# A change to a kernel

A Trainium2 kernel in raw Bass. Each change is traced through the code before it is run; then its result is given, and at the end why.

## The inputs

From the reference program:

~~~python
kernel_name = 'mk_xattn_seq_d4_seqx_r8_913f70'
~~~

The reference program's inputs, by name, type and shape:

~~~text
x: float32 [4, 512, 128]
ctx_2048: float32 [4, 77, 256]
mask_S_fk1: float32 [512]
mask_S_fk0: float32 [512]
L0_xattn_Wq: float32 [128, 1024]
L0_xattn_Wk: float32 [256, 1024]
L0_xattn_Wv: float32 [256, 1024]
L0_xattn_Wo: float32 [1024, 128]
L0_xattn_bo: float32 [128]
L0_xattn_token_indices_A: int32 [2]
L0_xattn_token_indices_B: int32 [2]
L1_xattn_wq: float32 [128, 128]
L1_xattn_wk: float32 [256, 32]
L1_xattn_wv: float32 [256, 32]
L1_xattn_wo: float32 [128, 128]
L1_xattn_norm_w: float32 [128]
L2_xattn_Wq: float32 [128, 1024]
L2_xattn_Wk: float32 [256, 1024]
L2_xattn_Wv: float32 [256, 1024]
L2_xattn_Wo: float32 [1024, 128]
L2_xattn_bo: float32 [128]
L2_xattn_token_indices_A: int32 [2]
L2_xattn_token_indices_B: int32 [2]
L3_xattn_Wq: float32 [128, 1024]
L3_xattn_Wk: float32 [256, 1024]
L3_xattn_Wv: float32 [256, 1024]
L3_xattn_Wo: float32 [1024, 128]
L3_xattn_bo: float32 [128]
L3_xattn_token_indices_A: int32 [2]
L3_xattn_token_indices_B: int32 [2]
~~~

## The kernel

This version passes the check below. Parts that the changes do not touch are left out, as marked.

~~~python
from contextlib import ExitStack
import concourse.bass as bass
from concourse import mybir
F32 = mybir.dt.float32
F32R = mybir.dt.float32r
I32 = mybir.dt.int32
ALU = mybir.AluOpType
ACT = mybir.ActivationFunctionType
AX = mybir.AxisListType
LAYERS = 4
BATCH, SEQ, C = 4, 512, 128
KEYS, CTX = 77, 256
HEADS, HDIM = 16, 64
INNER = HEADS * HDIM
P = 128
TILES = BATCH * SEQ // P
TPB = SEQ // P
HK = HEADS * KEYS
BK = BATCH * KEYS
# ... lines 20 to 30 stand in the diff
WRING = 5
# ... lines 32 to 39 stand in the diff
SPLIT = [piece for piece in PIECES if piece[1] != "wo"]
# ... lines 41 to 65 stand in the diff
            -1: only("w", l, 1, 2), 0: only("w", l, 3, 4), 1: only("w", l, 5, 6) if l else [],
            2: (only("w", l, 7) if l else []) + only("vw", l, 0), 3: only("vw", l, 1, 2), 4: only("vw", l, BATCH, 3)
            }.get(s, [])
SPLIT_AT = {-16: ("wk", 0), -15: ("wk", 1), -14: ("wk", 2), -13: ("wk", 3), -12: ("wq", 0), -9: ("wq", 1),
            -8: ("wv", 0), -7: ("wv", 1), -6: ("wv", 2), -5: ("wv", 3)}
def extras(t):
    steps = []
    for l in range(LAYERS):
        s = t - l * TILES
        if l >= 1 or s >= -3:
# ... lines 76 to 83 stand in the diff
LAST = LAYERS - 1
def outputs(t):
# ... lines 86 to 91 stand in the diff
        at = [(LAST, n) for n in {13: range(18, 22), 14: range(22, 24), 15: range(24, 28), 16: range(28, 32)}[s]]
    steps = []
    for l, n in at:
        each, part = divmod(n, len(out_parts(l)))
        steps.append([("out", l, n)])
        if part == len(out_parts(l)) - 1:
# ... lines 98 to 104 stand in the diff
        if l == LAST and n == 31:
# ... lines 106 to 117 stand in the diff
         + only("split", 0, ("wq", 0)) + only("k", 0, 1) + [("marks", 0, 0)] + only("m", 0, 0, 1) + only("split", 0, ("wq", 1))
         + only("k", 0, 2) + [("x", 0, 0)] + only("m", 0, 2, 3) + only("k", 0, 3) + only("m", 0, 4, 5)
         + only("split", 0, ("wv", 0)) + only("m", 0, 6, 7) + [("x", 0, 1)]
         + only("split", 0, ("wv", 1), ("wv", 2)) + [("x", 0, 2)] + only("split", 0, ("wv", 3)) + [("x", 0, 3)])
SCHEDULE = FIRST
for at_tile in range(-3, LAYERS * TILES + 1):
    SCHEDULE = SCHEDULE + step_of(at_tile)
COUNT = {}
for done in SCHEDULE:
    COUNT[done[0]] = COUNT.get(done[0], 0) + 1
# ... lines 128 to 142 stand in the diff
        free_banks.append(BANK[key])
        BEFORE[key] = LAST_USE.get(BANK[key])
        LAST_USE[BANK[key]] = key
        full += 1 if step[0] in ("k", "v") and step[1] == NORMED else BANKS[step[0]][i]
        FULL[key] = full
# ... lines 148 to 154 stand in the diff
    with ExitStack() as stack:
        def sb(name, shape, dt=F32):
            return stack.enter_context(nc.sbuf_tensor(name, shape, dt))
        def lent(name, shape, dt=F32):
            with nc.sbuf_tensor(name, shape, dt) as tensor:
                return tensor
        def sem(name):
# ... lines 162 to 175 stand in the diff
        sumsq = sb("sumsq", [P, TILES])
        msum = sb("msum", [P, TILES])
        inv = sb("inv", [P, TILES])
        ctx_sb = sb("ctx_sb", [KEYS, BATCH, CTX])
        ctx_hi = sb("ctx_hi", [P, KC, BK], F32R)
        ctx_lo = sb("ctx_lo", [P, KC, BK], F32R)
        w_sb = lent("w_sb", [P, WRING, PIECE])
# ... lines 183 to 193 stand in the diff
        mx = sb("mx", [P, RING, HEADS])
        tot = sb("tot", [P, RING, HEADS])
        rec = sb("rec", [P, RING, HEADS])
        pT = sb("pT", [P, 2, NCHUNK, SEQ])
        used = [0]
        def scratch(*shape):
# ... lines 200 to 202 left out
            at = used[0]
# ... lines 204 to 229 left out
        order = sb("order", [KEYS, LAYERS, KEYS])
        s_idx, s_const, s_ctx, s_x = sem("s_idx"), sem("s_const"), sem("s_ctx"), sem("s_x")
        s_load = [sem(f"s_load{i}") for i in range(WRING)]
        s_stored = sem("s_stored")
        s_zero, s_half, s_setup = sem("s_zero"), sem("s_half"), sem("s_setup")
        s_marked, s_cum_mm, s_order = sem("s_marked"), sem("s_cum_mm"), sem("s_order")
        s_sides, s_ind_mm, s_ind = sem("s_sides"), sem("s_ind_mm"), sem("s_ind")
# ... lines 237 to 242 stand in the diff
        s_out, s_resid = sem("s_out"), sem("s_resid")
        s_xsq, s_msum, s_inv = sem("s_xsq"), sem("s_msum"), sem("s_inv")
        out_dram = out.rearrange("b (t p) c -> p (b t) c", p=P)
        block = stack.enter_context(nc.Block())
        def by_head(ap):
            return ap.rearrange("p (h k) -> p h k", k=KEYS)
        def slot_banks(step, l, n, i=0):
            return BANK[step, l, n, i]
        def piece_slot(l, name, i):
            return PIECE_AT[l, name, i] % WRING
        def halves(w_part, l, name, i):
            at = w_part[:, piece_slot(l, name, i), 0:cols_of(l, name)]
            return at.rearrange("p (k n) -> p k n", k=KC)
        def by_pair(w_part, l, name, c):
            return w_part[:, piece_slot(l, name, c // 4), c % 4 * C:(c % 4 + 1) * C]
        def run(does):
            for name, l, n in SCHEDULE:
                if name in does:
                    does[name](l, n)
# ... lines 262 to 264 left out
        def place(l, b):
            return b if l % 2 else BATCH - 1 - b
# ... lines 267 to 272 left out
        def _(sp):
            sp.dma_start(idx_sb[:], idx).then_inc(s_idx, 16)
            sp.dma_start(vectors_sb[:], vectors).then_inc(s_const, 16)
            for n, (l, name, i) in enumerate(PIECES):
                if n >= WRING:
# ... lines 278 to 280 left out
                    sp.wait_ge(s_full, FULL[last])
                cols = cols_of(l, name)
                sp.dma_start(w_sb[:, n % WRING, 0:cols], w[n, :, 0:cols]).then_inc(s_load[n % WRING], 16)
                if n == WRING - 1:
                    for b in range(BATCH):
                        sp.dma_start(xT[:, b], x[b]).then_inc(s_x, 16)
            l = LAYERS - 1
            for g, (t, n) in enumerate(outs(l)):
                key = ("final", l, g, 0)
                if key in BY_DVE:
                    sp.wait_ge(s_dve, BY_DVE[key])
                else:
                    sp.wait_ge(s_act, BY_ACT[key])
                sp.dma_start(out_dram[:, t:t + n], out_sb[:, g].rearrange("p (t c) -> p t c", c=C)
                             ).then_inc(s_stored, 16)
            sp.wait_ge(s_stored, 16 * len(outs(l)))
        @block.tensor
# ... lines 298 to 304 stand in the diff
                    pe.wait_ge(s_dve, BY_DVE[before])
                elif before:
                    pe.wait_ge(s_act, BY_ACT[before])
                return slot_banks(step, l, n, i)
            def wait_split(l, name, i):
                piece = (l, name, i)
                if piece in SPLIT_BY_VECTOR:
                    pe.wait_ge(s_wlo_dve, SPLIT_BY_VECTOR.index(piece) + 1)
                else:
                    pe.wait_ge(s_wlo, len([p for p in SPLIT[:SPLIT.index(piece) + 1] if p not in SPLIT_BY_VECTOR]))
            pe.wait_ge(s_zero, 1)
# ... lines 316 to 319 left out
            nc.tensor.matmul(ps[0:KEYS, SETUP_BANK, LAYERS:2 * LAYERS], upto_sb, marked, start=True, stop=True).then_inc(s_cum_mm, 1)
# ... lines 321 to 325 left out
                                 start=True, stop=True).then_inc(s_ind_mm, 1)
            def turn_ctx(l, _):
                bank = take("ctx", l, 0)
                if l == 0:
                    pe.wait_ge(s_order, 1)
# ... lines 331 to 338 stand in the diff
            def context_product(bank, l, name, p, u):
                hi, lo = halves(w_hi, l, name, p), halves(w_lo, l, name, p)
                at = slice(u * P, (u + 1) * P)
                passes = [(part[:, kc, at], context[:, kc])
                          for kc in range(KC) for part, context in ((hi, ctx_hi), (hi, ctx_lo), (lo, ctx_hi))]
                for n, (part, context) in enumerate(passes):
                    mm = nc.tensor.matmul(ps[:, bank + u, 0:BK], part, context, start=(n == 0), stop=(n == len(passes) - 1))
                mm.then_inc(s_full, 1)
            def k(l, p):
                bank = take("k", l, p)
                wait_split(l, "wk", p)
                if p == 0:
                    pe.wait_ge(s_dve, BY_DVE["ctx", l, 0, 0])
                for u in range(1 if l == NORMED else 2):
                    context_product(bank, l, "wk", p, u)
            def v(l, p):
                bank = take("v", l, p)
                wait_split(l, "wv", p)
                for u in range(1 if l == NORMED else 2):
# ... lines 358 to 367 stand in the diff
                        mm = nc.tensor.matmul(ps[:, bank + i, 0:BK], q[rows], kT[rows, n], start=(step == 0), stop=(step == 2))
                        if step == 2:
                            mm.then_inc(s_full, 1)
            def w_(l, c):
                bank = take("w", l, c)
# ... lines 373 to 384 stand in the diff
                    flat = vwT[:, place(l, b)].rearrange("p h k -> p (h k)")
                    for c in range(8):
                        mm = nc.tensor.transpose(ps[:, bank + c // 4, c % 4 * P:(c % 4 + 1) * P],
                                                 flat[:, c * P:(c + 1) * P], ident_sb)
                        if c % 4 == 3:
                            mm.then_inc(s_full, 1)
                else:
                    for i in range(2 * BATCH):
                        at, rows = CHUNKS[8 + i % 2]
                        flat = vwT[:, place(l, i // 2)].rearrange("p h k -> p (h k)")
                        mm = nc.tensor.transpose(ps[0:rows, bank + i // 4, i % 4 * P:(i % 4 + 1) * P],
# ... lines 396 to 407 stand in the diff
                at_batch = l % 2 + place(l, b)
                flat_hi, flat_lo = (m_[:, at_batch].rearrange("p h k -> p (h k)") for m_ in (m_hi, m_lo))
                for bank, (at, n) in enumerate(SCORE_COLS):
                    for step, (x_, m_) in enumerate(((hi, flat_hi), (hi, flat_lo), (lo, flat_hi))):
                        mm = nc.tensor.matmul(ps[:, bank, 0:n], x_, m_[:, at:at + n], start=(step == 0), stop=(step == 2))
                mm.then_inc(s_scores, 1)
# ... lines 414 to 430 stand in the diff
                b, j = t // TPB, t % TPB
                if part == 0:
                    pe.wait_ge(s_act, max(BY_ACT["turn", l, t + tiles - 1, 1], BY_ACT["vw", l, b, 0]))
                    if nth("residual", l, g) >= 2:
                        pe.wait_ge(s_resid, nth("residual", l, g) - 1)
                if parts[part][1] == NCHUNK:
                    pe.wait_ge(s_act, BY_ACT["vw", l, BATCH, 0])
                for c in range(*parts[part]):
                    rows = CHUNKS[c][1]
                    mm = nc.tensor.matmul(ps[:, OUT_BANK, 0:tiles * P], vw[0:rows, b, c],
                                          pT[0:rows, b % 2, c, j * P:(j + tiles) * P],
                                          start=(c == 0), stop=(c == NCHUNK - 1))
                if part == len(parts) - 1:
                    mm.then_inc(s_out, 1)
            def sums(l, g):
                bank = take("sums", l, g)
                pe.wait_ge(s_xsq, g + 1)
                for j in range(TPB):
                    mm = nc.tensor.matmul(ps[:, bank, j:j + 1], xsq[:, j * P:(j + 1) * P], ones[:], start=True, stop=True)
                mm.then_inc(s_full, 1)
            def final(l, g):
                bank = take("final", l, g)
                pe.wait_ge(s_resid, nth("residual", l, g))
                b, cols = x_cols(l, g)
                for j in range(2):
                    mm = nc.tensor.transpose(ps[:, bank, j * P:(j + 1) * P],
# ... lines 457 to 463 stand in the diff
            act.dma_start(ctx_sb[:], ctx).then_inc(s_ctx, 16)
# ... lines 465 to 474 stand in the diff
                act.wait_ge(s_full, FULL["ctx", l, 0, 0])
                nc.scalar.copy(ctx_hi[:], ps[:, bank:bank + 2, 0:BK]).then_inc(s_act, 1)
# ... lines 477 to 484 stand in the diff
                n = 1 if l == NORMED else 2
                nc.scalar.copy(vT[:, 2 * p:2 * p + n], ps[:, bank:bank + n, 0:BK]).then_inc(s_act, 1)
            def two_heads(tensor, c):
                return tensor[:, :, 2 * c:2 * c + 2].rearrange("p b h k -> p h b k")
            def m(l, c):
                bank = slot_banks("m", l, c)
                act.wait_ge(s_full, FULL["m", l, c, 0])
                both = ps[:, bank:bank + 2, 0:BK].rearrange("p h (b k) -> p h b k", k=KEYS)
                nc.scalar.copy(two_heads(m_hi[:, places(l)], c), both).then_inc(s_act, 1)
            def w_(l, c):
                bank = slot_banks("w", l, c)
                act.wait_ge(s_full, FULL["w", l, c, 0])
                nc.scalar.copy(two_heads(vwT, c), ps[:, bank:bank + 2, 0:BK].rearrange("p h (b k) -> p h b k", k=KEYS)
                               ).then_inc(s_act, 1)
            def keep_vw(l, b):
# ... lines 500 to 506 stand in the diff
                    nc.scalar.copy(vw[:, :, 8], by_chunk[:, :, 0])
                    nc.scalar.copy(vw[0:LAST_ROWS, :, 9], by_chunk[0:LAST_ROWS, :, 1]).then_inc(s_act, 1)
            def keep_pT(l, t):
                b, j = t // TPB, t % TPB
                to = pT[:, b % 2, :, j * P:(j + 1) * P]
                bank = slot_banks("turn", l, t, 0)
                for i in range(2):
                    act.wait_ge(s_full, FULL["turn", l, t, 0] - 1 + i)
                    last = nc.scalar.copy(to[:, 4 * i:4 * i + 4], ps[:, bank + i].rearrange("p (c n) -> p c n", n=P))
# ... lines 516 to 521 stand in the diff
                act.wait_ge(s_shift, l * TILES + t + 1)
                if l == NORMED:
                    if t % TPB == 0:
                        act.wait_ge(s_inv, t // TPB + 1)
                    scale = inv[:, t:t + 1]
                else:
                    scale = HDIM ** -0.5
                nc.scalar.activation(prob[:, t % RING], prob[:, t % RING], ACT.Exp, scale=scale).then_inc(s_exp, 1)
            def first_x(_, b):
                act.wait_ge(s_x, 16 * BATCH)
# ... lines 532 to 542 stand in the diff
                nc.scalar.copy(sumsq[:, TPB * g:TPB * (g + 1)], ps[:, bank, 0:TPB]).then_inc(s_act, 1)
            def final(l, g):
                if ("final", l, g, 0) in BY_DVE:
                    return
                bank = slot_banks("final", l, g)
# ... lines 548 to 554 stand in the diff
            def chain(ins):
# ... lines 556 to 562 stand in the diff
                last = nc.vector.tensor_scalar(hit[:, side], idx_f, key_sb[:, side:side + 1], None, ALU.is_equal)
            chain(last)
            chain(nc.vector.tensor_tensor(hit[:, 0], hit[:, 0], hit[:, 1], ALU.max))
            nc.vector.tensor_tensor(in_b, hit[:, 0, :, 2], hit[:, 0, :, 3], ALU.max)
# ... lines 567 to 587 left out
            def marks(_, n):
# ... lines 589 to 593 left out
                for side, to in ((0, bias_a), (1, bias)):
                    last = nc.vector.tensor_tensor(to[:], side_bias[:, side].unsqueeze(1).unsqueeze(3).to_broadcast(wide),
                                                   in_place[:, :, side].unsqueeze(2).to_broadcast(wide), ALU.mult)
                last.then_inc(s_bias, 1)
                dve.wait_ge(s_bias, 1)
                nc.vector.tensor_tensor(bias[:], bias[:], bias_a[:], ALU.add).then_inc(s_bias, 1)
            def split_w(l, piece):
                if (l, *piece) not in SPLIT_BY_VECTOR:
                    return
                at, cols = PIECE_AT[(l, *piece)] % WRING, cols_of(l, piece[0])
                dve.wait_ge(s_whi, nth("split", l, piece))
                nc.vector.tensor_tensor(w_lo[:, at, 0:cols], w_sb[:, at, 0:cols], w_hi[:, at, 0:cols].bitcast(F32),
                                        ALU.subtract).then_inc(s_wlo_dve, 1)
            def turn_ctx(l, _):
                bank = slot_banks("ctx", l, 0)
                dve.wait_ge(s_act, BY_ACT["ctx", l, 0, 0])
# ... lines 610 to 620 stand in the diff
                both = ps[:, bank:bank + 2, 0:BK].rearrange("p h (b k) -> p h b k", k=KEYS)
                hi, lo = (m_[:, places(l), 2 * c:2 * c + 2].rearrange("p b h k -> p h b k") for m_ in (m_hi, m_lo))
                nc.vector.tensor_tensor(lo, both, hi.bitcast(F32), ALU.subtract).then_inc(s_dve, 1)
            def shift(l, t):
                n = l * TILES + t
                dve.wait_ge(s_scores, n + 1)
                by_heads = by_head(scores_ps)
                if l != NORMED:
# ... lines 629 to 631 left out
                    nc.vector.tensor_tensor(places, places, bias[:, l, t % TPB].unsqueeze(1).to_broadcast(
                        [P, HEADS, MARKED]), ALU.add).then_inc(s_biased, 1)
                    dve.wait_ge(s_biased, nth("shift", l, t) - (TILES if l > NORMED else 0))
                nc.vector.tensor_reduce(mx[:, t % RING], by_heads, AX.X, ALU.max).then_inc(s_max, 1)
# ... lines 636 to 654 left out
            def final(l, g):
# ... lines 656 to 658 left out
                dve.wait_ge(s_full, FULL["final", l, g, 0])
                nc.vector.tensor_copy(out_sb[:, g], ps[:, bank, 0:2 * C]).then_inc(s_dve, 1)
# ... lines 661 to 663 left out
        def _(pool):
# ... lines 665 to 668 left out
            def split_w(l, piece):
                if (l, *piece) in SPLIT_BY_VECTOR:
                    return
                at, cols = PIECE_AT[(l, *piece)] % WRING, cols_of(l, piece[0])
# ... lines 673 to 691 stand in the diff
                pool.wait_ge(s_act, BY_ACT["sums", l, g, 0])
                nc.gpsimd.tensor_scalar(msum[:, at], sumsq[:, at], NORMED_HDIM / C, NORMED_HDIM * NORM_EPS, ALU.mult, ALU.add
                                        ).then_inc(s_msum, 1)
                pool.wait_ge(s_msum, g + 1)
                nc.gpsimd.tensor_tensor(inv[:, at], msum[:, at], halfs[:, at], ALU.pow).then_inc(s_inv, 1)
            def normalise(l, t):
                pool.wait_ge(s_rec, l * TILES + t + 1)
# ... lines 699 to 742 stand in the diff
    bo = np.stack([a[name + "bo"] if name else np.zeros((C,), np.float32) for name in big], axis=1)
    none = np.full((2,), -1000, np.int32)
    rows = [np.concatenate([a[name + "token_indices_A"], a[name + "token_indices_B"]] if name else [none, none])
# ... lines 746 to 752 stand in the diff
    return d
def kernel(**inputs):
    import numpy as np
    import concourse.bacc as bacc
# ... lines 757 to 767 left out
~~~

## The check

Each version is built for the chip and then run in the instruction-level simulator with its race detector on. The run must end, and the outputs must be finite and agree with the reference within bounds. A version can fail by a data race, a semaphore race, a deadlock, NaN or inf, wrong values, a read of memory that it has not written, or a refusal by the build. The simulator fills memory that was never written with NaN and refuses most reads of bytes that still belong to an earlier tile.

## Change 1, to the kernel above

~~~diff
--- before.py
+++ after.py
@@ -20,11 +20,17 @@
 CHUNKS = [(c * P, min(P, HK - c * P)) for c in range((HK + P - 1) // P)]
 NCHUNK = len(CHUNKS)
 LAST_ROWS = CHUNKS[-1][1]
+GROUPS, GROUP_HEADS = 4, 4
+GK = GROUP_HEADS * KEYS
+REST = GK - 2 * P
+EVEN_CHUNKS, ODD_CHUNKS = (0, P), (REST, REST + P)
+NORMED_CHUNKS = ([(2 * GK * i + at, P) for i in range(2) for at in (*EVEN_CHUNKS, *(GK + at for at in ODD_CHUNKS))]
+                 + [(2 * GK * i + 2 * P, 2 * REST) for i in range(2)])
 KC = CTX // P
 PAIRS = INNER // P
 SUPPRESS = 20.0
 NORMED, NORM_EPS = 1, 1e-5
-NORMED_HDIM, NORMED_GROUPS = C // HEADS, 4
+NORMED_HDIM = C // HEADS
 RING = 4
 MARKED = 4
 PIECE = 512
@@ -32,8 +38,9 @@
 SCORE_COLS = [(0, 512), (512, 512), (1024, HK - 1024)]
 SETUP_BANK, OUT_BANK = 2, 7
 def pieces(l):
-    many = [0] if l == NORMED else [0, 1, 2, 3]
-    return ([("wk", i) for i in many] + [("wq", i) for i in range(2)] + [("wv", i) for i in many]
+    if l == NORMED:
+        return [("wk", 0), ("wv", 0)]
+    return ([("wk", i) for i in range(4)] + [("wq", i) for i in range(2)] + [("wv", i) for i in range(4)]
             + [("wo", i) for i in range(2)])
 PIECES = [(l, name, i) for l in range(LAYERS) for name, i in pieces(l)]
 PIECE_AT = {piece: n for n, piece in enumerate(PIECES)}
@@ -41,25 +48,28 @@
 SPLIT_BY_VECTOR = [(0, "wk", 1), (0, "wk", 3)]
 def cols_of(l, name):
     return 2 * P if l == NORMED and name in ("wk", "wv") else PIECE
-def k_pair(l, c):
-    return 0 if l == NORMED else c // 2
-def k_unit(l, c):
-    return 0 if l == NORMED else c
+def chunks(l):
+    return NORMED_CHUNKS if l == NORMED else CHUNKS
 def paired(l):
     return l == LAYERS - 1
 def outs(l):
     return [(t, 2) for t in range(0, TILES, 2)] if paired(l) else [(t, 4) for t in range(0, TILES, 4)]
 def out_parts(l):
+    if l == NORMED:
+        return [(0, NCHUNK)]
     at = [0, 2, 5, 7, 10] if paired(l) else [0, 1, 2, 3, 5, 6, 7, 8, 10]
     return list(zip(at, at[1:]))
 def only(name, l, *ns):
-    has = {"split": lambda n: n in pieces(l), "k": lambda n: n <= k_pair(l, PAIRS - 1), "v": lambda n: n <= k_pair(l, PAIRS - 1)}
+    has = {"split": lambda n: n in pieces(l)}
     return [(name, l, n) for n in ns if name not in has or has[name](n)]
 def products(l, s):
     if l == 0:
         first = {-3: only("v", l, 0, 1), -2: only("v", l, 2, 3), -1: only("w", l, 0, 1, 2, 3), 0: only("w", l, 4, 5, 6, 7)}
         if s <= 0:
             return first.get(s, [])
+    if l == NORMED:
+        return {-11: [("ctx", l, 0)], -10: [("k", l, 0)], -9: [("blocks", l, 0)], -4: [("v", l, 0)], -3: [("blocks", l, 1)],
+                -2: [("blocks", l, 2)], 1: [("vw", l, 0)], 2: [("vw", l, 1)], 3: [("vw", l, 2)], 4: [("vw", l, 3)]}.get(s, [])
     return {-11: [("ctx", l, 0)], -10: only("k", l, 0), -9: only("k", l, 1, 2), -8: only("m", l, 0, 1),
             -7: only("k", l, 3) + only("m", l, 2), -6: only("m", l, 3, 4), -5: only("m", l, 5, 6),
             -4: only("m", l, 7) + only("v", l, 0), -3: only("v", l, 1, 2), -2: only("v", l, 3) + only("w", l, 0),
@@ -76,8 +86,6 @@
             steps += products(l, s)
             if s in SPLIT_AT:
                 steps += only("split", l, SPLIT_AT[s])
-            if l == NORMED and SPLIT_AT.get(s + 1, ("", 0))[0] == "wq":
-                steps += [("scale", l, SPLIT_AT[s + 1])]
     return steps
 def tile(name, t):
     return [(name, t // TILES, t % TILES)] if 0 <= t < LAYERS * TILES else []
@@ -86,6 +94,13 @@
     if t < 4:
         return [], []
     l, s = divmod(t - 4, TILES)
+    if l == NORMED:
+        b = s // 4
+        if s % 4 == 0:
+            return [("o", l, b)], []
+        if s % 4 == 1:
+            return [("out", l, b), ("residual", l, b)], []
+        return [], [("newx", l, b)] if s % 4 == 2 else []
     at = [(l, 2 * s), (l, 2 * s + 1)]
     if t >= LAST * TILES + 13:
         s = t - LAST * TILES
@@ -98,7 +113,7 @@
             steps[-1] += [("residual", l, each)]
         if l < LAST and n >= 8 and part == 0:
             steps[-1] += [("newx", l, each - 1)]
-        if LAST >= l >= 1 and n == 0:
+        if l == LAST and n == 0:
             steps[-1] += [("newx", l - 1, BATCH - 1)]
         if l == LAST and n >= 4 and part == 2:
             steps[-1] += [("final", l, each - 1)]
@@ -106,12 +121,14 @@
             steps[-1] += [("final", l, each)]
         if l == NORMED - 1 and n >= 8 and part == 2:
             steps[-1] += [("sums", NORMED, each - 1)]
-        if l == NORMED and n == 2:
-            steps[-1] += [("sums", NORMED, BATCH - 1)]
     return steps[0], sum(steps[1:], [])
 def step_of(t):
     first, rest = outputs(t)
     steps = tile("scores", t + 3)
+    if t == NORMED * TILES + 4:
+        steps += [("newx", NORMED - 1, BATCH - 1), ("sums", NORMED, BATCH - 1)]
+    if t == 0:
+        steps += [("scale", NORMED, 0)]
     steps += tile("turn", t) + first + tile("shift", t + 3) + extras(t) + tile("exp", t + 3)
     return steps + tile("sum", t + 2) + rest
 FIRST = (only("split", 0, ("wk", 0), ("wk", 1), ("wk", 2)) + [("ctx", 0, 0)] + only("split", 0, ("wk", 3)) + only("k", 0, 0)
@@ -128,15 +145,18 @@
     COUNT[done] = COUNT[done[0]]
 def nth(name, l, n):
     return COUNT[name, l, n]
-SLOTS = {"ctx": 1, "k": 1, "m": 1, "v": 1, "w": 1, "vw": 1, "turn": 2, "sums": 1, "final": 1}
-BANKS = {"ctx": (2,), "k": (2,), "m": (2,), "v": (2,), "w": (2,), "vw": (2,), "turn": (2, 1), "sums": (1,), "final": (1,)}
-FREED_BY_DVE = ("ctx", "k", "m")
+SLOTS = {"ctx": 1, "k": 1, "m": 1, "v": 1, "w": 1, "vw": 1, "turn": 2, "newx": 1, "o": 1, "sums": 1, "final": 1}
+BANKS = {"ctx": (2,), "k": (2,), "m": (2,), "v": (2,), "w": (2,), "vw": (2,), "turn": (2, 1), "newx": (1,), "o": (1,),
+         "sums": (1,), "final": (1,)}
+FREED_BY_DVE = [("ctx", l) for l in range(LAYERS)] + [(name, l) for name in ("k", "m") for l in range(LAYERS) if l != NORMED]
 BANK, BEFORE, FULL, BY_ACT, BY_DVE, LAST_USE = {}, {}, {}, {}, {}, {}
 free_banks = [0, 3, 5]
 full = by_act = by_dve = 0
 for step in SCHEDULE:
     if step[0] == "scores" and 0 in free_banks:
         free_banks.remove(0)
+    if step[0] == "newx" and step[1] != NORMED - 1:
+        continue
     for i in range(SLOTS.get(step[0], 0)):
         key = (*step, i)
         BANK[key] = free_banks.pop(0)
@@ -148,7 +168,7 @@
         if not (step[0] == "final" and step[2] % 2):
             by_act += 1
             BY_ACT[key] = by_act
-        if step[0] in FREED_BY_DVE or step[0] == "final" and step[2] % 2:
+        if step[0:2] in FREED_BY_DVE or step[0] == "final" and step[2] % 2:
             by_dve += 1
             BY_DVE[key] = by_dve
 def build(nc, x, ctx, w, vectors, idx, ranks, out):
@@ -162,14 +182,19 @@
             return stack.enter_context(nc.semaphore(name))
         ps = stack.enter_context(nc.psum_tensor("ps", [P, 8, 512], F32))
         scores_ps = ps[:, 0:3].rearrange("p a n -> p (a n)")[:, 0:HK]
-        vectors_sb = sb("vectors_sb", [P, P + LAYERS + C + 2 * TPB])
-        ident_sb = vectors_sb[:, 0:P]
-        bo_sb = vectors_sb[:, P:P + LAYERS]
-        norm_w = vectors_sb[:, P + LAYERS:P + LAYERS + C]
-        mask_sb = vectors_sb[:, P + LAYERS + C:].rearrange("p (s j) -> p s j", j=TPB)
-        xsq = sb("xsq", [P, SEQ])
+        vectors_sb = sb("vectors_sb", [P, 3 * P + LAYERS + 1 + 2 * TPB + 3 * GROUP_HEADS + 2])
+        ident_sb, wq_normed, wo_normed = (vectors_sb[:, i * P:(i + 1) * P] for i in range(3))
+        others_sb = vectors_sb[:, 3 * P:]
+        bo_sb = others_sb[:, 0:LAYERS]
+        norm_w = others_sb[:, LAYERS:LAYERS + 1]
+        mask_sb = others_sb[:, LAYERS + 1:LAYERS + 1 + 2 * TPB].rearrange("p (s j) -> p s j", j=TPB)
+        head_of_two = others_sb[:, LAYERS + 1 + 2 * TPB:LAYERS + 1 + 2 * TPB + 2 * GROUP_HEADS]
+        head_of_one = others_sb[:, LAYERS + 1 + 2 * TPB + 2 * GROUP_HEADS:LAYERS + 1 + 2 * TPB + 3 * GROUP_HEADS]
+        neighbours = others_sb[:, LAYERS + 1 + 2 * TPB + 3 * GROUP_HEADS:]
         xT = sb("xT", [P, BATCH, SEQ])
+        queries = lent("queries", [P, BATCH, SEQ])
         xT_hi = sb("xT_hi", [P, BATCH, SEQ], F32R)
+        group_out = lent("group_out", [P, BATCH, SEQ])
         xT_lo = sb("xT_lo", [P, BATCH, SEQ], F32R)
         ones = sb("ones", [P, 1])
         halfs = sb("halfs", [P, TILES])
@@ -183,11 +208,17 @@
         w_lo = sb("w_lo", [P, WRING, PIECE], F32R)
         out_sb = lent("out_sb", [P, TILES // 2, 2 * C])
         w_hi = sb("w_hi", [P, WRING, PIECE], F32R)
+        m_first = lent("m_first", [P, BATCH + 1, HK])
         m_hi = sb("m_hi", [P, BATCH + 1, HEADS, KEYS], F32R)
+        m_second = lent("m_second", [P, BATCH + 1, HK])
         m_lo = sb("m_lo", [P, BATCH + 1, HEADS, KEYS], F32R)
         vwT = lent("vwT", [P, BATCH, HEADS, KEYS])
         kT_hi = sb("kT_hi", [P, PAIRS, BK], F32R)
         kT_lo = sb("kT_lo", [P, PAIRS, BK], F32R)
+        group_keys = [m_[:, BATCH].rearrange("p (b n) -> p b n", b=2) for m_ in (m_first, m_second)]
+        spare = vwT[:].rearrange("p b h k -> p (b h k)")
+        key_copies, xsq = spare[:, 0:BK], spare[:, BK:BK + SEQ]
+        group_values = spare[:, BATCH * HK // 2:BATCH * HK // 2 + BATCH * (GK + 2 * REST)].rearrange("p (b n) -> p b n", b=BATCH)
         vw = sb("vw", [P, BATCH, NCHUNK, C])
         vT = vw[:, 0:2].rearrange("p b c n -> p (b c n)")[:, 0:PAIRS * BK].rearrange("p (c n) -> p c n", n=BK)
         prob = sb("prob", [P, RING, HK])
@@ -237,6 +268,7 @@
         s_bias, s_scaled = sem("s_bias"), sem("s_scaled")
         s_whi, s_wlo, s_wlo_dve = sem("s_whi"), sem("s_wlo"), sem("s_wlo_dve")
         s_full, s_act, s_dve = sem("s_full"), sem("s_act"), sem("s_dve")
+        s_blocks, s_first = sem("s_blocks"), sem("s_first")
         s_xhi, s_xlo = sem("s_xhi"), sem("s_xlo")
         s_scores, s_biased, s_max, s_shift = sem("s_scores"), sem("s_biased"), sem("s_max"), sem("s_shift")
         s_exp, s_sum, s_rec, s_prob = sem("s_exp"), sem("s_sum"), sem("s_rec"), sem("s_prob")
@@ -298,7 +330,7 @@
         def _(pe):
             def keep_warm(n):
                 for _ in range(n):
-                    nc.tensor.matmul(ps[:, OUT_BANK], xsq[:, 0:P], xsq[:], start=True, stop=True)
+                    nc.tensor.matmul(ps[:, OUT_BANK], xsq[:, 0:P], xsq, start=True, stop=True)
             def take(step, l, n, i=0):
                 before = BEFORE[step, l, n, i]
                 if before in BY_DVE:
@@ -331,8 +363,8 @@
                     pe.wait_ge(s_ctx, 16)
                 for kc in range(KC):
                     for b in range(BATCH):
-                        mm = nc.tensor.matmul(ps[:, bank + kc, place(l, b) * KEYS:(place(l, b) + 1) * KEYS], ctx_sb[:, b, kc * P:(kc + 1) * P],
-                                              order[:, l], start=True, stop=True)
+                        at = place(l, b) * KEYS
+                        mm = nc.tensor.transpose(ps[:, bank + kc, at:at + KEYS], ctx_sb[:, b, kc * P:(kc + 1) * P], order[:, l])
                     mm.then_inc(s_full, 1)
                 if l == 0:
                     keep_warm(1)
@@ -358,10 +390,10 @@
                     context_product(bank, l, "wv", p, u)
             def m(l, c):
                 bank = take("m", l, c)
-                pe.wait_ge(s_dve, BY_DVE["k", l, k_pair(l, c), 0])
+                pe.wait_ge(s_dve, BY_DVE["k", l, c // 2, 0])
                 if c % 4 == 0:
                     wait_split(l, "wq", c // 4)
-                q_hi, q_lo, n = by_pair(w_hi, l, "wq", c), by_pair(w_lo, l, "wq", c), k_unit(l, c)
+                q_hi, q_lo, n = by_pair(w_hi, l, "wq", c), by_pair(w_lo, l, "wq", c), c
                 for step, (q, kT) in enumerate(((q_hi, kT_hi), (q_hi, kT_lo), (q_lo, kT_hi))):
                     for i in range(2):
                         rows = slice(HDIM * i, HDIM * i + HDIM)
@@ -373,12 +405,21 @@
                 if c % 4 == 0:
                     at = PIECE_AT[l, "wo", c // 4]
                     pe.wait_ge(s_load[at % WRING], 16 * (at // WRING + 1))
-                pe.wait_ge(s_act, BY_ACT["v", l, k_pair(l, c), 0])
+                pe.wait_ge(s_act, BY_ACT["v", l, c // 2, 0])
                 for i in range(2):
                     rows = slice(HDIM * i, HDIM * i + HDIM)
-                    nc.tensor.matmul(ps[:, bank + i, 0:BK], by_pair(w_sb, l, "wo", c)[rows], vT[rows, k_unit(l, c)],
+                    nc.tensor.matmul(ps[:, bank + i, 0:BK], by_pair(w_sb, l, "wo", c)[rows], vT[rows, c],
                                      start=True, stop=True).then_inc(s_full, 1)
+            def turn_group_values(l, b):
+                bank = take("vw", l, b)
+                pe.wait_ge(s_blocks, 3)
+                for c, at in enumerate((*EVEN_CHUNKS, *ODD_CHUNKS)):
+                    mm = nc.tensor.transpose(ps[:, bank, c * P:(c + 1) * P], group_values[:, b, at:at + P], ident_sb)
+                mm.then_inc(s_full, 1)
+                nc.tensor.transpose(ps[0:2 * REST, bank + 1, 0:P], group_values[:, b, GK:], ident_sb).then_inc(s_full, 1)
             def turn_vw(l, b):
+                if l == NORMED:
+                    return turn_group_values(l, b)
                 bank = take("vw", l, b)
                 pe.wait_ge(s_act, BY_ACT["w", l, PAIRS - 1, 0])
                 if b < BATCH:
@@ -396,12 +437,37 @@
                                                  flat[:, at:at + rows], ident_sb)
                         if i % 4 == 3:
                             mm.then_inc(s_full, 1)
+            def query(l, b):
+                if l + 1 != NORMED:
+                    return
+                bank = take("newx", l, b)
+                pe.wait_ge(s_scaled, 1)
+                pe.wait_ge(s_resid, nth("residual", l, b))
+                nc.tensor.matmul(ps[:, bank], wq_normed, xT[:, b], start=True, stop=True).then_inc(s_full, 1)
+            def group_scores(l, t):
+                b, j = t // TPB, t % TPB
+                if j == 0:
+                    pe.wait_ge(s_act, BY_ACT["newx", l - 1, b, 0])
+                    pe.wait_ge(s_blocks, 1)
+                pe.wait_ge(s_shift, l * TILES + t)
+                for step, (half, at, n) in enumerate(((0, 512, 104), (1, 1024, 208), (0, 0, 512), (1, 616, 408))):
+                    rows = slice(HDIM * half, HDIM * half + HDIM)
+                    keys = group_keys[b // 2][rows, b % 2, at - 2 * GK * half:at - 2 * GK * half + n]
+                    if step == 3:
+                        pe.wait_ge(s_first, t + 1)
+                    mm = nc.tensor.matmul(ps[:, at // 512, at % 512:at % 512 + n], queries[rows, b, j * P:(j + 1) * P],
+                                          keys, start=True, stop=True)
+                    if step == 0:
+                        mm.then_inc(s_first, 1)
+                mm.then_inc(s_scores, 1)
             def scores(l, t):
+                if l == NORMED:
+                    return group_scores(l, t)
                 b, j = t // TPB, t % TPB
                 if t == 0:
                     pe.wait_ge(s_dve, BY_DVE["m", l, PAIRS - 1, 0])
                 if j == 0:
-                    pe.wait_ge(s_xlo, l * BATCH + b + 1)
+                    pe.wait_ge(s_xlo, (l - (l > NORMED)) * BATCH + b + 1)
                 if l * TILES + t >= 1:
                     pe.wait_ge(s_shift, l * TILES + t)
                 hi, lo = xT_hi[:, b, j * P:(j + 1) * P], xT_lo[:, b, j * P:(j + 1) * P]
@@ -414,17 +480,32 @@
             def turn(l, t):
                 pe.wait_ge(s_prob, l * TILES + t + 1)
                 bank = take("turn", l, t, 0)
-                for c in range(8):
+                for c, (at, rows) in enumerate(chunks(l)[0:8]):
                     mm = nc.tensor.transpose(ps[:, bank + c // 4, c % 4 * P:(c % 4 + 1) * P],
-                                             prob[:, t % RING, c * P:(c + 1) * P], ident_sb)
+                                             prob[:, t % RING, at:at + rows], ident_sb)
                     if c % 4 == 3:
                         mm.then_inc(s_full, 1)
                 bank = take("turn", l, t, 1)
-                for i in range(2):
-                    at, rows = CHUNKS[8 + i]
+                for i, (at, rows) in enumerate(chunks(l)[8:10]):
                     mm = nc.tensor.transpose(ps[0:rows, bank, i * P:(i + 1) * P], prob[:, t % RING, at:at + rows], ident_sb)
                 mm.then_inc(s_full, 1)
+            def group_outputs(l, b):
+                bank = take("o", l, b)
+                pe.wait_ge(s_act, max(BY_ACT["turn", l, TPB * b + TPB - 1, 1], BY_ACT["vw", l, b, 0]))
+                for c in range(3):
+                    for group in range(GROUPS):
+                        at = 2 * group + c if c < 2 else 8 + group // 2
+                        rows, columns = chunks(l)[at][1], slice(group * P // GROUPS, (group + 1) * P // GROUPS)
+                        values = vw[0:rows, b, 2 * (group % 2) + c if c < 2 else 4, columns]
+                        mm = nc.tensor.matmul(ps[columns, bank], values, pT[0:rows, b % 2, at],
+                                              start=(c == 0), stop=(c == 2))
+                mm.then_inc(s_full, 1)
             def output(l, n):
+                if l == NORMED:
+                    pe.wait_ge(s_act, BY_ACT["o", l, n, 0])
+                    pe.wait_ge(s_resid, nth("residual", l, n) - 1)
+                    nc.tensor.matmul(ps[:, OUT_BANK], wo_normed, group_out[:, n], start=True, stop=True).then_inc(s_out, 1)
+                    return
                 parts = out_parts(l)
                 g, part = n // len(parts), n % len(parts)
                 t, tiles = outs(l)[g]
@@ -457,7 +538,7 @@
                                              xT[:, b, cols.start + j * P:cols.start + (j + 1) * P], ident_sb)
                 mm.then_inc(s_full, 1)
             run({"marks": marks, "ctx": turn_ctx, "k": k, "v": v, "m": m, "w": w_, "vw": turn_vw, "scores": scores,
-                 "turn": turn, "out": output, "sums": sums, "final": final})
+                 "turn": turn, "o": group_outputs, "out": output, "newx": query, "sums": sums, "final": final})
         @block.scalar
         def _(act):
             act.dma_start(ranks_sb, ranks).then_inc(s_idx, 16)
@@ -465,10 +546,7 @@
             def split_w(l, piece):
                 name, i = piece
                 at, cols = PIECE_AT[l, name, i], cols_of(l, name)
-                if l == NORMED and name == "wq":
-                    act.wait_ge(s_scaled, nth("scale", l, piece))
-                else:
-                    act.wait_ge(s_load[at % WRING], 16 * (at // WRING + 1))
+                act.wait_ge(s_load[at % WRING], 16 * (at // WRING + 1))
                 nc.scalar.copy(w_hi[:, at % WRING, 0:cols], w_sb[:, at % WRING, 0:cols]).then_inc(s_whi, 1)
             def turn_ctx(l, _):
                 bank = slot_banks("ctx", l, 0)
@@ -477,8 +555,10 @@
             def k(l, p):
                 bank = slot_banks("k", l, p)
                 act.wait_ge(s_full, FULL["k", l, p, 0])
-                n = 1 if l == NORMED else 2
-                nc.scalar.copy(kT_hi[:, 2 * p:2 * p + n], ps[:, bank:bank + n, 0:BK]).then_inc(s_act, 1)
+                if l == NORMED:
+                    nc.scalar.copy(key_copies, ps[:, bank, 0:BK]).then_inc(s_act, 1)
+                    return
+                nc.scalar.copy(kT_hi[:, 2 * p:2 * p + 2], ps[:, bank:bank + 2, 0:BK]).then_inc(s_act, 1)
             def v(l, p):
                 bank = slot_banks("v", l, p)
                 act.wait_ge(s_full, FULL["v", l, p, 0])
@@ -500,7 +580,10 @@
                 bank = slot_banks("vw", l, b)
                 act.wait_ge(s_full, FULL["vw", l, b, 0])
                 both = ps[:, bank:bank + 2].rearrange("p a n -> p (a n)")
-                if b < BATCH:
+                if l == NORMED:
+                    nc.scalar.copy(vw[:, b, 0:4].rearrange("p c n -> p (c n)"), ps[:, bank])
+                    nc.scalar.copy(vw[0:2 * REST, b, 4], ps[0:2 * REST, bank + 1, 0:C]).then_inc(s_act, 1)
+                elif b < BATCH:
                     nc.scalar.copy(vw[:, b, 0:8].rearrange("p c n -> p (c n)"), both).then_inc(s_act, 1)
                 else:
                     by_chunk = both.rearrange("p (b c n) -> p b c n", c=2, n=C)
@@ -516,6 +599,10 @@
                 last.then_inc(s_act, 1)
                 bank = slot_banks("turn", l, t, 1)
                 act.wait_ge(s_full, FULL["turn", l, t, 1])
+                if l == NORMED:
+                    both = ps[0:2 * REST, bank, 0:2 * P].rearrange("p (c n) -> p c n", n=P)
+                    nc.scalar.copy(to[0:2 * REST, 8:10], both).then_inc(s_act, 1)
+                    return
                 nc.scalar.copy(to[:, 8], ps[:, bank, 0:P])
                 nc.scalar.copy(to[0:LAST_ROWS, 9], ps[0:LAST_ROWS, bank, P:2 * P]).then_inc(s_act, 1)
             def exp(l, t):
@@ -532,11 +619,19 @@
                 nc.scalar.copy(xT_hi[:, b], xT[:, b]).then_inc(s_xhi, 1)
             def split_x(l, g):
                 act.wait_ge(s_resid, nth("residual", l, g))
-                nc.scalar.copy(xT_hi[:, g], xT[:, g]).then_inc(s_xhi, 1)
                 if l == NORMED - 1:
                     if g >= 1:
                         act.wait_ge(s_full, FULL["sums", NORMED, g - 1, 0])
-                    nc.scalar.activation(xsq[:], xT[:, g], ACT.Square).then_inc(s_xsq, 1)
+                    nc.scalar.activation(xsq, xT[:, g], ACT.Square).then_inc(s_xsq, 1)
+                    bank = slot_banks("newx", l, g)
+                    act.wait_ge(s_full, FULL["newx", l, g, 0])
+                    nc.scalar.copy(queries[:, g], ps[:, bank]).then_inc(s_act, 1)
+                    return
+                nc.scalar.copy(xT_hi[:, g], xT[:, g]).then_inc(s_xhi, 1)
+            def group_outputs(l, b):
+                bank = slot_banks("o", l, b)
+                act.wait_ge(s_full, FULL["o", l, b, 0])
+                nc.scalar.copy(group_out[:, b], ps[:, bank]).then_inc(s_act, 1)
             def keep_sums(l, g):
                 bank = slot_banks("sums", l, g)
                 act.wait_ge(s_full, FULL["sums", l, g, 0])
@@ -548,7 +643,7 @@
                 act.wait_ge(s_full, FULL["final", l, g, 0])
                 nc.scalar.copy(out_sb[:, g], ps[:, bank, 0:2 * C]).then_inc(s_act, 1)
             run({"split": split_w, "ctx": turn_ctx, "k": k, "v": v, "m": m, "w": w_, "vw": keep_vw, "turn": keep_pT,
-                 "exp": exp, "x": first_x, "newx": split_x, "sums": keep_sums, "final": final})
+                 "exp": exp, "x": first_x, "newx": split_x, "o": group_outputs, "sums": keep_sums, "final": final})
         @block.vector
         def _(dve):
             done = [0]
@@ -556,7 +651,7 @@
                 done[0] += 1
                 ins.then_inc(s_setup, 1)
                 dve.wait_ge(s_setup, done[0])
-            nc.vector.memset(xsq[:], 0.0).then_inc(s_zero, 1)
+            nc.vector.memset(xsq, 0.0).then_inc(s_zero, 1)
             dve.wait_ge(s_idx, 32)
             chain(nc.vector.tensor_copy(idx_f, idx_sb[:]))
             for side in range(2):
@@ -610,11 +705,12 @@
                 nc.vector.tensor_tensor(ctx_lo[:], ps[:, bank:bank + 2, 0:BK], ctx_hi[:].bitcast(F32), ALU.subtract
                                         ).then_inc(s_dve, 1)
             def k(l, p):
+                if l == NORMED:
+                    return
                 bank = slot_banks("k", l, p)
-                n = 1 if l == NORMED else 2
                 dve.wait_ge(s_act, BY_ACT["k", l, p, 0])
-                nc.vector.tensor_tensor(kT_lo[:, 2 * p:2 * p + n], ps[:, bank:bank + n, 0:BK],
-                                        kT_hi[:, 2 * p:2 * p + n].bitcast(F32), ALU.subtract).then_inc(s_dve, 1)
+                nc.vector.tensor_tensor(kT_lo[:, 2 * p:2 * p + 2], ps[:, bank:bank + 2, 0:BK],
+                                        kT_hi[:, 2 * p:2 * p + 2].bitcast(F32), ALU.subtract).then_inc(s_dve, 1)
             def m(l, c):
                 bank = slot_banks("m", l, c)
                 dve.wait_ge(s_act, BY_ACT["m", l, c, 0])
@@ -673,19 +769,41 @@
                 pool.wait_ge(s_whi, nth("split", l, piece))
                 nc.gpsimd.tensor_tensor(w_lo[:, at, 0:cols], w_sb[:, at, 0:cols], w_hi[:, at, 0:cols].bitcast(F32),
                                         ALU.subtract).then_inc(s_wlo, 1)
-            def scale_w(l, piece):
-                at = PIECE_AT[(l, *piece)]
-                if piece[1] == 0:
-                    pool.wait_ge(s_const, 16)
-                pool.wait_ge(s_load[at % WRING], 16 * (at // WRING + 1))
-                rows = w_sb[:, at % WRING].rearrange("p (c n) -> p c n", n=C)
-                nc.gpsimd.tensor_tensor(rows, rows, norm_w.unsqueeze(1).to_broadcast([P, PIECE // C, C]), ALU.mult
-                                        ).then_inc(s_scaled, 1)
+            def scale_w(l, _):
+                pool.wait_ge(s_const, 16)
+                nc.gpsimd.tensor_tensor(wq_normed, wq_normed, norm_w.to_broadcast([P, C]), ALU.mult).then_inc(s_scaled, 1)
+            def blocks(l, n):
+                if n == 0:
+                    pool.wait_ge(s_act, BY_ACT["k", l, 0, 0])
+                    wide = [P, 2, 2 * GROUP_HEADS, KEYS]
+                    for i, keys in enumerate(group_keys):
+                        copies = key_copies[:, 2 * i * KEYS:2 * (i + 1) * KEYS].rearrange("p (b k) -> p b k", k=KEYS)
+                        last = nc.gpsimd.tensor_tensor(keys.rearrange("p b (h k) -> p b h k", k=KEYS),
+                                                       copies.unsqueeze(2).to_broadcast(wide),
+                                                       head_of_two.unsqueeze(1).unsqueeze(3).to_broadcast(wide), ALU.mult)
+                    last.then_inc(s_blocks, 1)
+                    return
+                values = vT[:, 0].rearrange("p (b k) -> p b k", k=KEYS)
+                if n == 1:
+                    pool.wait_ge(s_act, BY_ACT["v", l, 0, 0])
+                    wide = [P, BATCH, GROUP_HEADS, KEYS]
+                    nc.gpsimd.tensor_tensor(group_values[:, :, 0:GK].rearrange("p b (h k) -> p b h k", k=KEYS),
+                                            values.unsqueeze(2).to_broadcast(wide),
+                                            head_of_one.unsqueeze(1).unsqueeze(3).to_broadcast(wide), ALU.mult).then_inc(s_blocks, 1)
+                    return
+                for i, key in ((0, KEYS - REST), (1, 0)):
+                    wide = [P, BATCH, REST]
+                    last = nc.gpsimd.tensor_tensor(
+                        group_values[:, :, GK + i * REST:GK + (i + 1) * REST], values[:, :, key:key + REST],
+                        neighbours[:, i:i + 1].unsqueeze(1).to_broadcast(wide), ALU.mult)
+                last.then_inc(s_blocks, 1)
             def first_x(_, b):
                 pool.wait_ge(s_xhi, b + 1)
                 nc.gpsimd.tensor_tensor(xT_lo[:, b], xT[:, b], xT_hi[:, b].bitcast(F32), ALU.subtract).then_inc(s_xlo, 1)
             def split_x(l, g):
-                pool.wait_ge(s_xhi, (l + 1) * BATCH + g + 1)
+                if l == NORMED - 1:
+                    return
+                pool.wait_ge(s_xhi, l * BATCH + g + 1)
                 nc.gpsimd.tensor_tensor(xT_lo[:, g], xT[:, g], xT_hi[:, g].bitcast(F32), ALU.subtract).then_inc(s_xlo, 1)
             def sums(l, g):
                 at = slice(TPB * g, TPB * (g + 1))
@@ -699,44 +817,28 @@
                 nc.gpsimd.tensor_tensor(by_head(prob[:, t % RING]), by_head(prob[:, t % RING]),
                                         rec[:, t % RING].unsqueeze(2).to_broadcast([P, HEADS, KEYS]),
                                         ALU.mult).then_inc(s_prob, 1)
-            run({"split": split_w, "scale": scale_w, "x": first_x, "newx": split_x, "sums": sums, "sum": normalise})
+            run({"split": split_w, "scale": scale_w, "blocks": blocks, "x": first_x, "newx": split_x, "sums": sums, "sum": normalise})
 def lay_out(inputs):
     import numpy as np
     big = ("L0_xattn_", None, "L2_xattn_", "L3_xattn_")
     a = {k: np.asarray(v) for k, v in inputs.items()}
     x = a["x"]
     d = {"x": x.transpose(0, 2, 1), "ctx": a["ctx_2048"].transpose(1, 0, 2)}
-    def row(half, c, i):
-        return HDIM * half + NORMED_HDIM * (c // NORMED_GROUPS) + i
-    def small_kv(weights):
-        full = np.zeros((CTX, P), np.float32)
-        for g in range(NORMED_GROUPS):
-            at = HDIM * (g // 2) + NORMED_HDIM * (g % 2)
-            full[:, at:at + NORMED_HDIM] = weights[:, g * NORMED_HDIM:(g + 1) * NORMED_HDIM]
-        return full
-    def small_heads(weights):
-        full = np.zeros((PAIRS, P, C), np.float32)
-        for c in range(PAIRS):
-            for half in range(2):
-                h = PAIRS * half + c
-                at = row(half, c, 0)
-                full[c, at:at + NORMED_HDIM] = weights[h * NORMED_HDIM:(h + 1) * NORMED_HDIM]
-        return full
+    def by_head(weights):
+        each = weights.reshape(CTX, GROUPS, 1, NORMED_HDIM)
+        return np.broadcast_to(each, (CTX, GROUPS, GROUP_HEADS, NORMED_HDIM)).reshape(CTX, P)
     def in_halves(weights):
         return weights.reshape(KC, P, -1).transpose(1, 0, 2)
     w = np.zeros((len(PIECES), P, PIECE), np.float32)
     for n, (l, name, i) in enumerate(PIECES):
         if name in ("wk", "wv"):
             if l == NORMED:
-                piece = in_halves(small_kv(a["L1_xattn_" + name]))
+                piece = in_halves(by_head(a["L1_xattn_" + name]))
             else:
                 piece = in_halves(a[big[l] + name.replace("w", "W")][:, 2 * P * i:2 * P * (i + 1)])
         else:
-            if l == NORMED:
-                of_pairs = small_heads(a["L1_xattn_wq"].T if name == "wq" else a["L1_xattn_wo"])
-            else:
-                whole = a[big[l] + "Wq"].T if name == "wq" else a[big[l] + "Wo"]
-                of_pairs = whole.reshape(PAIRS, P, C)
+            whole = a[big[l] + "Wq"].T if name == "wq" else a[big[l] + "Wo"]
+            of_pairs = whole.reshape(PAIRS, P, C)
             piece = of_pairs[4 * i:4 * i + 4].transpose(1, 0, 2)
         w[n, :, 0:cols_of(l, name)] = piece.reshape(P, -1)
     d["w"] = w
@@ -746,7 +848,12 @@
             for name in big]
     d["idx"] = np.broadcast_to(np.stack(rows).astype(np.int32), (KEYS, LAYERS, 4))
     masks = np.stack([a["mask_S_fk1"], a["mask_S_fk0"]]).reshape(2, TPB, P).transpose(2, 0, 1)
-    d["vectors"] = np.concatenate([np.eye(P, dtype=np.float32), bo, np.broadcast_to(a["L1_xattn_norm_w"], (P, C)), masks.reshape(P, -1)], axis=1)
+    head = np.arange(P)[:, None] // NORMED_HDIM % (2 * GROUP_HEADS)
+    d["vectors"] = np.concatenate(
+        [np.eye(P, dtype=np.float32), a["L1_xattn_wq"], a["L1_xattn_wo"], bo, a["L1_xattn_norm_w"][:, None],
+         masks.reshape(P, -1), head == np.arange(2 * GROUP_HEADS)[None, :],
+         head % GROUP_HEADS == np.arange(GROUP_HEADS)[None, :], head == GROUP_HEADS - 1, head == GROUP_HEADS],
+        axis=1).astype(np.float32)
     at = np.arange(KEYS, dtype=np.float32)
     d["ranks"] = np.concatenate([np.stack([at, at - KEYS], axis=1), np.broadcast_to(at, (KEYS, KEYS)),
                                  (at[:, None] < at[None, :]), (at[:, None] >= at[None, :])], axis=1).astype(np.float32)
~~~

### Trace

1. Hunks in order.
- Constants: GROUPS, GK=308, REST=52, NORMED_CHUNKS; NORMED_GROUPS goes.
- `pieces(1)` is only wk0 and wv0. `k_pair`/`k_unit` go; `chunks` arrives.
- `products`, `extras`, `outputs`, `step_of`: layer 1 steps become k, blocks 0-2, v, vw 0-3, o, out, newx; one `scale` at t=0.
- Bank tables gain newx (layer 0 only) and o; `FREED_BY_DVE` goes per layer.
- SBUF: `vectors_sb` is 411 columns; lent `queries`, `group_out`, `m_first`, `m_second`; `xsq`, `key_copies`, `group_values` are views of vwT.
- Semaphores s_blocks, s_first.
- PE: ctx by `transpose`; turn_group_values, query, group_scores, group_outputs, layer-1 output.
- ACT: k, keep_vw, keep_pT, split_x, group_outputs. DVE: k skips layer 1. Pool: scale_w, blocks, split_x counts.
- Host: `by_head`, `vectors`.

2. Space and vectors. `vectors_sb` grows by 143 floats (572 B) while the 2048 B `xsq` allocation goes, so space shrinks. Widths: 128·3+4+1+8+8+4+2=411; the host joins 384+4+1+8+8+4+1+1=411. The slices match that order.

3. Aliases. Each `lent` is followed by the tensor taking its bytes: queries=xT_hi, group_out=xT_lo, m_first=m_hi, m_second=m_lo. vwT has 4·1232=4928 columns, kT_hi plus kT_lo 2·8·308=4928. key_copies is 0:308 and xsq 308:820 (kT_hi); group_values is 2464:4112 (kT_lo).

4. Is xsq overwritten while in use? The memset precedes s_zero; the printed `keep_warm(1)` follows the layer-0 ctx on PE. ACT's first kT_hi write waits `FULL["k",0,0,0]`, a later PE matmul. TensorE matmuls complete in program order, by the Trainium skill's TensorE page, so that read is over. Lines 316-319 and 321-325 are left out and may hold other warmers; nothing is concluded from them. Later, xsq is written after s_resid for layer 0, hence after the vwT transposes (t≤4); sums(1,3) at t=20 precedes k(2,0) at t=22. Safe on these lines.

5. key_copies: k(1,0) at t=6 follows vw(0,·) at t≤4 on PE. blocks 0 (t=7) waits `BY_ACT["k",1,0,0]`; kT_hi is rewritten at t=22, after scores that waited s_blocks≥1. group_values: blocks 1 and 2 (t=13, 14) wait on v; PE reads at t=17..20 after s_blocks≥3; DVE rewrites kT_lo from t=22. Each blocks call increments once, only on Pool: 1, 2, 3. Closed.

6. group_keys sits in slot 4 of m_first and m_second. Layer 0 uses `l % 2 + place` = 0..3, layer 2 again 0..3, layer 3 reaches slot 4 at t=40; the last layer-1 scores are at step 28. No overlap.

7. queries[:, g] overwrites xT_hi[:, g] after `FULL["newx",0,g,0]`, itself after residual(0,g), so all layer-0 scores of that batch are done. split_x(1,g) rewrites it after residual(1,g). group_out[:, b] is read by out(1,b); Pool's xT_lo write waits s_xhi, after that residual. s_xhi: 4 from first_x, layer 1 gives 5..8, Pool waits `l*BATCH+g+1` = 5..8. s_xlo in layer 2: `(2-1)*4+b+1` = 5..8. Counts agree.

8. group_scores columns. Pieces: 512..616 (bank 1, offset 0), 1024..1232 (bank 2), 0..512 (bank 0), 616..1024 (bank 1, offset 104). Local ranges: 512..616, 408..616, 0..512, 0..408, all within 616. Do rows 0-63 and rows 64-127 write bank 1 together? The PSUM page says different row tiles may not. `mm.then_inc(s_first, 1)` on step 0 and `pe.wait_ge(s_first, t + 1)` before step 3 separate them: tile 0 waits 1, tile 7 waits 8, tile 15 waits 16. Across tiles, s_shift separates. start=True clears bits, not the first 104 columns' data.

9. Head mapping. Row m is head m//8; key_copies repeats kv group h//4. head_of_two keeps m//8%8, so column half·616+h'·77+k is head 8·half+h'. Right.

10. Chunks: 0,128,360,488,616,744,976,1104 with 128 rows, 256 and 872 with 104. Group 1 uses entries 2,3 (cols 360..616) and values ODD_CHUNKS 52,180, which is 308+52 and 308+180. Rest: even head 3, keys 25..77 (cols 256..308), odd head 0, keys 0..52 (308..360); neighbours zero the other group's rows. Right.

11. group_outputs: four 32-partition column tiles interleave in one bank, each start=True on c=0. Does one clear another's partial sum? Zero regions are per bank × quadrant, so quadrants at 0/32/64/96 are independent. One increment follows the last matmul.

12. Counts. FULL: k, v add 1 in layer 1; vw adds 2 and turn_group_values increments twice; newx and o add 1. ACT increments once for each of k, newx, o, vw. DVE skips k(1), and `FREED_BY_DVE` omits it, so `take` falls to BY_ACT.

13. Cycles? Step 20: PE newx(0,3) waits residual(0,3) from step 19; ACT writes xsq before waiting on newx, then PE sums. Step 21: DVE residual(1,0) precedes shift(24), needing PE out(1,0), which needs ACT o(1,0) of step 20 and turn(21), whose prob comes from step 19. No cycle. exp(1,12) at step 25 follows sums(1,3) at step 20.

14. Weight ring: layer 1 is pieces 12, 13; layer 2 begins at 14. Piece 17 reuses 12's slot (k at t=6) and splits at t=19; piece 23 reuses 18 (m(2,3), t=26) and splits at t=27; piece 25 reuses 20 (v, t=28). All uses precede. Lines 278-280, which pick the wait, are left out, as is any other use of the removed names.

15. vw: v(1) at t=12 overwrites batch 0 values whose out ended at t=7. keep_vw(1,3) at step 20 follows out(0) of batch 3 at step 19. vT is read by blocks before keep_vw(1,0), through s_blocks≥3. pT slot 0 for tile 24 follows o(1,0) at step 20.

16. ctx transpose with `order` in place of identity. The skill gives a transpose as `in.T @ identity`, so a one-hot permutation reorders columns as the old matmul did; shapes 77×128 and 77×77 fit. That holds if order is one-hot; its building lines are left out. What a non-identity operand does in transpose mode is not otherwise stated.

17. Pool operands are SBUF only, at most three free dims, as in the DVE bias product. scale_w multiplies row c by norm_w[c] before s_scaled, which query waits for.

18. No fault follows from the printed lines. The riskiest access is the two row tiles in bank 1, closed by `pe.wait_ge(s_first, t + 1)`; the remaining doubt is the permuting transpose and left-out lines. A pass is expected.

Verdict before the run: it passes the check (chance of passing: 77 in 100).

### Result

The version passed the check. It also gave the right result on a Trainium2 chip.

## Why change 1 passed

A near version was refused by the build:

~~~text
AssertionError: matmul: the stationary operand (lhsT) lowers to [[4928, 128], [308, 2], [1, 52]], which must be a [K, M] pattern with exactly one free dimension (got 3 dims including the partition dim); slice or rearrange lhsT so its free dims merge (the compiler back end: "RHS AP can only have one free dimension")
  line 326, in build: @block.tensor
  line 540, in _: run({"marks": marks, "ctx": turn_ctx, "k": k, "v": v, "m": m, "w": w_, "vw": turn_vw, "scores": scores,
  line 290, in run: does[name](l, n)
  line 491, in turn: mm = nc.tensor.transpose(ps[0:rows, bank, i * P:(i + 1) * P], columns, ident_sb)
~~~

From that version to this one (the hunks that bear on the fault; 4 others are left out):

~~~diff
--- before.py
+++ after.py
@@ -24,5 +24,7 @@
 GK = GROUP_HEADS * KEYS
 REST = GK - 2 * P
-NORMED_CHUNKS = [(GK * i + at, P) for i in range(GROUPS) for at in (0, P)] + [(2 * GK * i, 2 * REST) for i in range(2)]
+EVEN_CHUNKS, ODD_CHUNKS = (0, P), (REST, REST + P)
+NORMED_CHUNKS = ([(2 * GK * i + at, P) for i in range(2) for at in (*EVEN_CHUNKS, *(GK + at for at in ODD_CHUNKS))]
+                 + [(2 * GK * i + 2 * P, 2 * REST) for i in range(2)])
 KC = CTX // P
 PAIRS = INNER // P
@@ -408,12 +411,11 @@
                     nc.tensor.matmul(ps[:, bank + i, 0:BK], by_pair(w_sb, l, "wo", c)[rows], vT[rows, c],
                                      start=True, stop=True).then_inc(s_full, 1)
-            def turn_group_values(l, n):
-                bank = take("vw", l, n)
+            def turn_group_values(l, b):
+                bank = take("vw", l, b)
                 pe.wait_ge(s_blocks, 3)
-                for i in range(2):
-                    for c, rows in enumerate((P, P, 2 * REST)):
-                        mm = nc.tensor.transpose(ps[0:rows, bank + i, c * P:(c + 1) * P],
-                                                 group_values[:, 2 * n + i, c * P:c * P + rows], ident_sb)
-                    mm.then_inc(s_full, 1)
+                for c, at in enumerate((*EVEN_CHUNKS, *ODD_CHUNKS)):
+                    mm = nc.tensor.transpose(ps[:, bank, c * P:(c + 1) * P], group_values[:, b, at:at + P], ident_sb)
+                mm.then_inc(s_full, 1)
+                nc.tensor.transpose(ps[0:2 * REST, bank + 1, 0:P], group_values[:, b, GK:], ident_sb).then_inc(s_full, 1)
             def turn_vw(l, b):
                 if l == NORMED:
@@ -486,17 +488,15 @@
                 bank = take("turn", l, t, 1)
                 for i, (at, rows) in enumerate(chunks(l)[8:10]):
-                    columns = prob[:, t % RING, at:at + rows]
-                    if l == NORMED:
-                        columns = prob[:, t % RING, at:at + 2 * GK].rearrange("p (g n) -> p g n", n=GK)[:, :, 2 * P:]
-                    mm = nc.tensor.transpose(ps[0:rows, bank, i * P:(i + 1) * P], columns, ident_sb)
+                    mm = nc.tensor.transpose(ps[0:rows, bank, i * P:(i + 1) * P], prob[:, t % RING, at:at + rows], ident_sb)
                 mm.then_inc(s_full, 1)
             def group_outputs(l, b):
                 bank = take("o", l, b)
-                pe.wait_ge(s_act, max(BY_ACT["turn", l, TPB * b + TPB - 1, 1], BY_ACT["vw", l, b // 2, 0]))
+                pe.wait_ge(s_act, max(BY_ACT["turn", l, TPB * b + TPB - 1, 1], BY_ACT["vw", l, b, 0]))
                 for c in range(3):
                     for group in range(GROUPS):
                         at = 2 * group + c if c < 2 else 8 + group // 2
                         rows, columns = chunks(l)[at][1], slice(group * P // GROUPS, (group + 1) * P // GROUPS)
-                        mm = nc.tensor.matmul(ps[columns, bank], vw[0:rows, b, c, columns], pT[0:rows, b % 2, at],
+                        values = vw[0:rows, b, 2 * (group % 2) + c if c < 2 else 4, columns]
+                        mm = nc.tensor.matmul(ps[columns, bank], values, pT[0:rows, b % 2, at],
                                               start=(c == 0), stop=(c == 2))
                 mm.then_inc(s_full, 1)
@@ -788,13 +787,14 @@
                 if n == 1:
                     pool.wait_ge(s_act, BY_ACT["v", l, 0, 0])
-                    parts = ((0, 0, 3, 0, KEYS),)
-                else:
-                    parts = ((3 * KEYS, 3, 1, 0, KEYS - REST), (2 * P, 4, 1, KEYS - REST, REST), (GK, 5, 1, KEYS - REST, REST))
-                for to, head, heads, key, keys in parts:
-                    wide = [P, BATCH, heads, keys]
+                    wide = [P, BATCH, GROUP_HEADS, KEYS]
+                    nc.gpsimd.tensor_tensor(group_values[:, :, 0:GK].rearrange("p b (h k) -> p b h k", k=KEYS),
+                                            values.unsqueeze(2).to_broadcast(wide),
+                                            head_of_one.unsqueeze(1).unsqueeze(3).to_broadcast(wide), ALU.mult).then_inc(s_blocks, 1)
+                    return
+                for i, key in ((0, KEYS - REST), (1, 0)):
+                    wide = [P, BATCH, REST]
                     last = nc.gpsimd.tensor_tensor(
-                        group_values[:, :, to:to + heads * keys].rearrange("p b (h k) -> p b h k", k=keys),
-                        values[:, :, key:key + keys].unsqueeze(2).to_broadcast(wide),
-                        head_of_one[:, head:head + heads].unsqueeze(1).unsqueeze(3).to_broadcast(wide), ALU.mult)
+                        group_values[:, :, GK + i * REST:GK + (i + 1) * REST], values[:, :, key:key + REST],
+                        neighbours[:, i:i + 1].unsqueeze(1).to_broadcast(wide), ALU.mult)
                 last.then_inc(s_blocks, 1)
             def first_x(_, b):
@@ -853,5 +853,5 @@
         [np.eye(P, dtype=np.float32), a["L1_xattn_wq"], a["L1_xattn_wo"], bo, a["L1_xattn_norm_w"][:, None],
          masks.reshape(P, -1), head == np.arange(2 * GROUP_HEADS)[None, :],
-         head % GROUP_HEADS == np.arange(GROUP_HEADS)[None, :], head == GROUP_HEADS - 1, head == 2 * GROUP_HEADS - 1],
+         head % GROUP_HEADS == np.arange(GROUP_HEADS)[None, :], head == GROUP_HEADS - 1, head == GROUP_HEADS],
         axis=1).astype(np.float32)
     at = np.arange(KEYS, dtype=np.float32)
~~~

The place where the near version broke is `turn` in layer 1. A pair of groups has `2 * GK` = 616 probability columns, which must be cut into 128-row chunks plus a remainder that TensorE can load as a stationary operand.

The near version cut both groups from their own start. Two tails of 52 remained, at columns 256 to 308 and 564 to 616, and it joined them with `.rearrange("p (g n) -> p g n", n=GK)[:, :, 2 * P:]`. The message gives that operand as `[[4928, 128], [308, 2], [1, 52]]`: 4928 is the row of `prob` (4 × 1232) and 308 the step between tails. The deciding rule comes from the message: lhsT must have exactly one free dimension.

This version starts the odd group's chunks at `ODD_CHUNKS = (REST, REST + P)`. Its spare 52 columns then lie at the front, next to the even tail: 128 + 128 + 104 + 128 + 128 = 616. The entry `(2 * GK * i + 2 * P, 2 * REST)` is one run, 256 to 360, so `prob[:, t % RING, at:at + rows]` has one free dimension.

The values follow the same cut: `GK + i * REST` takes keys 25 to 77 of the even group's last head and 0 to 52 of the odd group's first, masked by `head == GROUP_HEADS - 1` and `head == GROUP_HEADS`. `group_outputs` reads them as entry 4.

The trace in hindsight. Step 10 carried most weight: it recounted the chunk starts 0, 128, 360, 488 and the 104-column remainders at 256 and 872, and matched them to the values. It established the mapping but did not ask whether each slice is a single free dimension for the stationary operand; the near version was refused on exactly that, so the real risk was only partly closed.

Step 8's row-tile ordering through `s_first` is a sound argument that this message does not test. Step 16 rested on `order` being one-hot, whose building lines are left out; the right result on the chip settles that doubt for this kernel. Steps 4 and 14 also leaned on left-out lines, and the pass showed no fault there.

To carry over. When a change regroups columns fed to a TensorE transpose or matmul as the stationary operand, write out each slice's [step, count] pattern and check that one free dimension remains. When remainders are made adjacent to achieve this, recheck that the other operand's rows use the same cut and masks.
